# A change to a kernel

A Trainium2 kernel in raw Bass. Each change is traced through the code before it is run; then its result is given, and at the end why.

## The inputs

From the reference program:

~~~python
kernel_name = 'mk_adj_preln_d2_adj_r2_4a706d'
_drawn_inputs = setup_inputs
def setup_inputs(seed: int=0):
    np.random.seed(seed)
    _w = jnp.asarray
    def _rec_inputs():
        import jax
        import jax.numpy as jnp
        _gk = jax.random.key(seed)
        x = -0.0002928 + 1 * jax.random.normal(jax.random.fold_in(_gk, 1), (32, 256, 256), jnp.float32)
        _a = jax.random.bernoulli(jax.random.fold_in(_gk, 2), 0.015625, (32, 256, 256))
        _a = jnp.logical_or(_a, jnp.swapaxes(_a, -1, -2))
        _a = jnp.logical_or(_a, jnp.eye(256, dtype=bool))
        adj = _a.astype(jnp.int32)
        return (x, adj)
    x, adj = _rec_inputs()
    def _L0_gnn_setup():
        import jax, jax.numpy as jnp
        import numpy as np
        ALPHA = 0.2
        def _leaky(x):
            return jnp.where(x >= 0, x, ALPHA * x)
        key = jax.random.key(seed)
        k1, k2, k3, k4 = jax.random.split(key, 4)
        B, N, F_in, F_out = (4, 1024, 256, 256)
        h = jax.random.normal(k1, (B, N, F_in), dtype=jnp.float32)
        W = jax.random.normal(k2, (F_in, F_out), dtype=jnp.float32) * 0.05
        a = jax.random.normal(k3, (2 * F_out, 1), dtype=jnp.float32) * 0.05
        adj = jax.random.randint(k4, (B, N, N), 0, 2, dtype=jnp.int32)
        return {'h': h, 'W': W, 'a': a, 'adj': adj}
    _L0_gnn_all = _L0_gnn_setup()
    _L0_gnn_in = {k: v for k, v in _L0_gnn_all.items() if k in ('W', 'a')}
    del _L0_gnn_all
    def _L1_gnn_setup():
        import jax, jax.numpy as jnp
        import numpy as np
        B, N, H, NH = (8, 512, 256, 8)
        DK = H // NH
        key = jax.random.key(seed)
        ks = jax.random.split(key, 6)
        x = jax.random.normal(ks[0], (B, N, H), dtype=jnp.float32)
        adj = jax.random.randint(ks[1], (B, N, N), 0, 2, dtype=jnp.int32)
        adj = jnp.maximum(adj, jnp.eye(N, dtype=jnp.int32)[None])
        s = 1.0 / np.sqrt(H)
        Wq = jax.random.normal(ks[2], (H, H), dtype=jnp.float32) * s
        Wk = jax.random.normal(ks[3], (H, H), dtype=jnp.float32) * s
        Wv = jax.random.normal(ks[4], (H, H), dtype=jnp.float32) * s
        Wg = jax.random.normal(ks[5], (H, 2 * H), dtype=jnp.float32) * (1.0 / np.sqrt(2 * H))
        bg = jnp.zeros((H,), dtype=jnp.float32)
        return {'x': x, 'adj': adj, 'Wq': Wq, 'Wk': Wk, 'Wv': Wv, 'Wg': Wg, 'bg': bg}
    _L1_gnn_all = _L1_gnn_setup()
    _L1_gnn_in = {k: v for k, v in _L1_gnn_all.items() if k in ('Wq', 'Wk', 'Wv', 'Wg', 'bg')}
    del _L1_gnn_all
    return {'x': x, 'adj': adj, 'L0_gnn_W': _L0_gnn_in['W'], 'L0_gnn_a': _L0_gnn_in['a'], 'L1_gnn_Wq': _L1_gnn_in['Wq'], 'L1_gnn_Wk': _L1_gnn_in['Wk'], 'L1_gnn_Wv': _L1_gnn_in['Wv'], 'L1_gnn_Wg': _L1_gnn_in['Wg'], 'L1_gnn_bg': _L1_gnn_in['bg']}
def setup_inputs(seed=0):
    import zlib
    import numpy as np
    out = dict(_drawn_inputs(seed))
    spreads = {'L1_gnn_bg': (0.0, 0.539)}
    factors = {}
    for name, (base, spread) in spreads.items():
        noise = np.random.default_rng([zlib.crc32(name.encode()), seed]).standard_normal(out[name].shape)
        drawn = base * np.exp(spread * noise) if base else spread * noise
        out[name] = jnp.asarray(drawn.astype(out[name].dtype))
    for name, factor in factors.items():
        out[name] = (out[name] * factor).astype(out[name].dtype)
    return out
~~~

## The kernel

This version passes the check below. Parts that the changes do not touch are left out, as marked.

~~~python
import concourse.bass as bass
from concourse import mybir
from contextlib import ExitStack
def gnn_kernel(nc: bass.Bass, x, adj, w0, a0, wq, wk, wv, wg, bg, out):
    f32, f32r, bf16, i32 = mybir.dt.float32, mybir.dt.float32r, mybir.dt.bfloat16, mybir.dt.int32
    ALU = mybir.AluOpType
    ACT = mybir.ActivationFunctionType
    B, N, F = x.shape
    P = 128
    NH = 8
    DK = F // NH
    PAIRS = B // 2
    T = 2 * N // P
    NT = 2 * N
    FT = F // P
    HG = P // DK
    UN = 2 * NH
    NEG = -1e30
    BIG = 3e38
    SLOPE = 0.2
    EPS = 1e-5
    EMAX = 1e18
# ... lines 23 to 29 stand in the diff
    ctx = ExitStack()
    with ctx:
        def sb(name, shape, dt):
            return ctx.enter_context(nc.sbuf_tensor(name, shape, dt))
# ... lines 34 to 37 left out
        ident = sb("ident", [P, P], f32)
        identb = sb("identb", [P, P], bf16)
        ones = sb("ones", [P, DK], f32)
        w0h, w0l = sb("w0h", [P, FT, F + 2], f32r), sb("w0l", [P, FT, F + 2], f32r)
        wqh, wql = sb("wqh", [P, FT, F], f32r), sb("wql", [P, FT, F], f32r)
        wkh, wkl = sb("wkh", [P, FT, F], f32r), sb("wkl", [P, FT, F], f32r)
        wvh, wvl = sb("wvh", [P, FT, F], f32r), sb("wvl", [P, FT, F], f32r)
        wgh, wgl = sb("wgh", [P, 2 * FT, F], f32r), sb("wgl", [P, 2 * FT, F], f32r)
        nbg = sb("nbg", [P, FT], f32)
        eps = sb("eps", [P, 1], f32)
        tiny = sb("tiny", [1, 64], f32)
        X = sb("X", [P, T, F], f32)
        ADJ = sb("ADJ", [P, T, N], i32)
        CL = sb("CL", [P, T, N], bf16)
        M0 = sb("M0", [P, T, N], bf16)
        M1 = [sb(f"M1_{k}", [P, T, N], bf16) for k in range(2)]
        MN = [sb(f"MN_{k}", [P, T, N], bf16) for k in range(2)]
        XN = sb("XN", [P, T, F], f32)
# ... lines 56 to 61 stand in the diff
        PRQl = sb("PRQl", [P, FT, NT], f32)
        QS = [sb(f"QS_{k}", [P, NH, NT], f32r) for k in range(2)]
        KS = [sb(f"KS_{k}", [P, NH, NT], f32r) for k in range(2)]
        V = [sb(f"V_{k}", [P, T, F], f32) for k in range(2)]
        bst = sb("bst", [P, T, 6], f32)
# ... lines 67 to 70 left out
        ngm = sb("ngm", [P, T], f32)
        rs0 = sb("rs0", [P, T], f32)
        ri0 = sb("ri0", [P, T], f32)
        NM = sb("NM", [P, T, NH], f32)
# ... lines 75 to 77 left out
        C = sb("C", [P, FT, NT], f32)
        Ch, Cl = sb("Ch", [P, FT, NT], f32r), sb("Cl", [P, FT, NT], f32r)
        D = sb("D", [P, FT, NT], f32)
        G = sb("G", [P, FT, NT], f32)
        PR = [[WH[:, :, :].rearrange("p t f -> p (t f)")[:, 0:FT * NT].rearrange("p (f n) -> p f n", f=FT), PRQl[:, :, :]],
# ... lines 83 to 85 left out
        G0, G1, S0, S1, T0, T1, BC, BR = [bank(n) for n in ("G0", "G1", "S0", "S1", "T0", "T1", "BC", "BR")]
        SB, TB = [S0, S1], [T0, T1]
        c_made, w_in, a_in, wa_made, w_tr, w_hi, w_lo, ks_ones, bg_neg = [
            sem(n) for n in ("c_made", "w_in", "a_in", "wa_made", "w_tr", "w_hi", "w_lo", "ks_ones", "bg_neg")]
        x_in, adj_in, out_done = sem("x_in"), sem("adj_in"), sem("out_done")
        stacked = sems("stacked", 2)
        max_in = sems("max_in", 2)
        ln_bst, ln_mv, ln_log, ln_rstd, ln_xn = [sems(n, 2) for n in ("ln_bst", "ln_mv", "ln_log", "ln_rstd", "ln_xn")]
        h_t, h_hi, h_lo = sems("h_t", 4), sems("h_hi", 4), sems("h_lo", 4)
        xn_sub = sem("xn_sub")
        adj_cut, mn_made, adj_t, clt_made, m0_made, m1_made = [
            sem(n) for n in ("adj_cut", "mn_made", "adj_t", "clt_made", "m0_made", "m1_made")]
        wh_mm, wh_out, sib_t, e0_max, e0_nm, e0_ngm, e0_add, e0_leaky, e0_exp, e0_rinv, wh_norm = [
            sem(n) for n in ("wh_mm", "wh_out", "sib_t", "e0_max", "e0_nm", "e0_ngm", "e0_add", "e0_leaky", "e0_exp", "e0_rinv", "wh_norm")]
        hp_mm, hp_relu, hp_x, x1_made = [sem(n) for n in ("hp_mm", "hp_relu", "hp_x", "x1_made")]
        qk_mm, qk_hi, qk_lo = sem("qk_mm"), sem("qk_hi"), sem("qk_lo")
        v_mm, v_out = sem("v_mm"), sem("v_out")
        s_mm, s_max = sems("s_mm", 4), sems("s_max", 4)
        m_t, m_hi, m_lo = sem("m_t"), sem("m_hi"), sem("m_lo")
        st_mm, p_exp = sems("st_mm", 4), sems("p_exp", 4)
        pv_mm = sem("pv_mm")
        r_log, r_inv, c_made_, c_hi, c_lo, d_sub, d_made = [
            sem(n) for n in ("r_log", "r_inv", "c_out", "c_hi", "c_lo", "d_sub", "d_made")]
        z_mm, z_exp = sem("z_mm"), sem("z_exp")
        g_cut, g_log, g_made, gd_made, r_made = [sem(n) for n in ("g_cut", "g_log", "g_made", "gd_made", "r_made")]
        r_t, fin = sem("r_t"), sem("fin")
        def count(pair, k=1, per=1):
# ... lines 113 to 117 left out
        def after(eng, s, pair, k=1, per=1):
            value = count(pair, k, per)
            if value is not None:
                eng.wait_ge(s, value)
        slot = [0]
# ... lines 123 to 141 left out
        def prev(pair, n=1):
            return pair[0], pair[1] - n
# ... lines 144 to 148 left out
        def _(sp):
# ... lines 150 to 152 left out
            sp.dma_start(WH[:, 0:2, 0:F], w0.rearrange("(f p) o -> p f o", p=P)).then_inc(a_in, 16)
            sp.dma_start(E0[:, 2:4, :], a0.rearrange("(j o) u -> u j o", j=2).broadcast_to([P, 2, F])).then_inc(a_in, 16)
            for name, w in (("wq", wq), ("wk", wk), ("wv", wv)):
                sp.dma_start(stage[name], w.rearrange("(f p) c -> p f c", p=P)).then_inc(w_in, 16)
            sp.dma_start(G[:, :, :], wg.rearrange("(f p) c -> p f c", p=P)).then_inc(w_in, 16)
            with nc.allow_non_contiguous_dma(reason="256 numbers, once"):
                sp.dma_start(rstd[:, 0:2], bg.rearrange("(f p) -> p f", p=P)).then_inc(a_in, 16)
# ... lines 160 to 166 stand in the diff
                                sp.dma_start(dst[par][j * DK:(j + 1) * DK, g:NH:HG, :].bitcast(f32),
                                             PR[n][part][g * DK:(g + 1) * DK, :, :]).then_inc(stacked[n], 16)
            def maximum_rows(a, pair, par):
                after(sp, m_hi, pair, a + 1, 2)
                sp.dma_start(QS[par][KR:KR + 1, :, a * N:(a + 1) * N].bitcast(f32), MH[:, :].bitcast(f32)).then_inc(max_in[a], 16)
                after(sp, m_lo, pair, a + 1, 2)
                sp.dma_start(QS[par][KR + 1:KR + 2, :, a * N:(a + 1) * N].bitcast(f32), ML[:, :].bitcast(f32)).then_inc(max_in[a], 16)
            def body(i, par, A, Bs, Cs, more):
                b, c = prev(i), prev(i, 2)
                if A and more:
                    after(sp, adj_cut, i)
                    after(sp, mn_made, i)
                    sp.dma_start(ADJ[:, :, :], adj_v[pair_index(prev(i, -1))]).then_inc(adj_in, 16)
                if Bs:
                    maximum_rows(0, b, 1 - par)
                if Cs:
# ... lines 183 to 189 stand in the diff
                if Bs:
                    maximum_rows(1, b, 1 - par)
                if A:
# ... lines 193 to 195 left out
            sp.wait_ge(out_done, 2 * 16 * PAIRS)
        @block.gpsimd
        def _(pool):
# ... lines 199 to 225 left out
            def body(i, par, A, Bs, Cs, more):
# ... lines 227 to 231 left out
                if A:
                    after(pool, e0_max, i)
                    pool.tensor_tensor(E0[:, :, :], E0[:, :, :], over(WH[:, :, F + 1:F + 2], N), ALU.add).then_inc(e0_add, 1)
# ... lines 235 to 249 stand in the diff
            pipeline(pool, body)
        @block.scalar
        def _(act):
# ... lines 253 to 264 left out
            def inv_std(k, pair):
                after(act, ln_mv[k], pair)
                act.activation(rstd[:, :], mv[:, :, 1], ACT.Ln, bias=eps[:, 0:1]).then_inc(ln_log[k], 1)
                after(act, ln_log[k], pair)
                act.activation(rstd[:, :], rstd[:, :], ACT.Exp, scale=-0.5).then_inc(ln_rstd[k], 1)
            def relu_hi(layer, pair, dst, banks):
                for f in range(FT):
                    after(act, h_t[2 * layer + f], pair)
                    act.activation(dst[:, f, :], banks[f][:, :], ACT.Relu).then_inc(h_hi[2 * layer + f], 1)
            def exps(u, pair):
                unit(act, st_mm, pair, u)
                if u >= PTS:
                    after(act, pv_mm, pair, (u - PTS) // 4 + 1, 4)
                else:
                    after(act, pv_mm, prev(pair), (max(w for w in range(UN) if w % PTS == u)) // 4 + 1, 4)
                act.activation(PT[u % PTS][:, :], TB[u % 2][:, :], ACT.Exp, scale=SCALE).then_inc(p_exp[u % 4], 1)
            def inv_sum(a, pair):
                after(act, pv_mm, pair, 2 * a + 2, 4)
                after(act, c_made_, pair if a else prev(pair), 1 if a else 2, 2)
                act.activation(RI[:, :, :].rearrange("p f n -> p (f n)"), BR[:, :], ACT.Ln).then_inc(r_log, 1)
                after(act, r_log, pair, a + 1, 2)
                act.activation(RI[:, :, :], RI[:, :, :], ACT.Exp, scale=-1.0).then_inc(r_inv, 1)
# ... lines 287 to 363 stand in the diff
            for k in range(2):
                last = dve.memset(KS[k][KR:KM, :, :].bitcast(f32), 1.0)
            last.then_inc(ks_ones, 1)
# ... lines 367 to 372 left out
            for n, (ps, hi, lo) in enumerate(((S0, wqh, wql), (S1, wkh, wkl), (T0, wvh, wvl))):
                dve.wait_ge(w_hi, n + 1)
                dve.tensor_tensor(lo[:, :, :].rearrange("p f o -> p (f o)"), ps[:, :],
                                  hi[:, :, :].rearrange("p f o -> p (f o)").bitcast(f32), ALU.subtract).then_inc(w_lo, 1)
            for n, ps in enumerate((BC, BR)):
                dve.wait_ge(w_hi, 4 + n)
                dve.tensor_tensor(wgl[:, 2 * n:2 * n + 2, :].rearrange("p f o -> p (f o)"), ps[:, :],
                                  wgh[:, 2 * n:2 * n + 2, :].rearrange("p f o -> p (f o)").bitcast(f32), ALU.subtract).then_inc(w_lo, 1)
            dve.wait_ge(w_hi, 6)
# ... lines 382 to 390 stand in the diff
                    last = dve.bn_aggr(mv[:, t, :], bst[:, t, :])
                last.then_inc(ln_mv[k], 1)
            def relu_lo(layer, pair, dst, hi, banks):
                for f in range(FT):
                    after(dve, h_hi[2 * layer + f], pair)
                    dve.scalar_tensor_tensor(out=dst[:, f, :], in0=banks[f][:, :], scalar=0.0, in1=hi[:, f, :].bitcast(f32),
                                             op0=ALU.max, op1=ALU.subtract).then_inc(h_lo[2 * layer + f], 1)
            def score_max(u, pair, par):
                a, h = u // NH, u % NH
                if u == 0:
                    after_apart(dve, of_unit(s_mm, pair, u), (m_t, prev(pair), 2, 2))
                else:
                    after_apart(dve, of_unit(s_mm, pair, u))
                for t in range(2):
                    ps = SB[u % 2][:, t * N:(t + 1) * N]
                    last = dve.tensor_tensor_reduce(out=ps, in0=ps, in1=MN[par][:, 2 * a + t, :],
                                                    scale=-1.0, scalar=BIG, op0=ALU.add, op1=ALU.min,
                                                    accum_out=NM[:, 2 * a + t, h:h + 1])
                last.then_inc(s_max[u % 4], 1)
            def max_parts(a, pair, ps):
                after(dve, m_t, pair, a + 1, 2)
                after(dve, max_in[1 - a], pair if a else prev(pair), 32, 32)
                dve.tensor_copy(MH[:, :], ps[0:NH, 0:N]).then_inc(m_hi, 1)
                after(dve, m_hi, pair, a + 1, 2)
                dve.tensor_tensor(ML[:, :], ps[0:NH, 0:N], MH[:, :].bitcast(f32), ALU.subtract).then_inc(m_lo, 1)
            def attention_out(a, pair):
# ... lines 417 to 456 stand in the diff
                    dve.scalar_tensor_tensor(out=nm0[:, :], in0=mx0[:, :], scalar=-1.0, in1=WH[:, :, F + 1], op0=ALU.mult,
                                             op1=ALU.subtract).then_inc(e0_nm, 1)
# ... lines 459 to 516 stand in the diff
            pe.wait_ge(c_made, 6)
            srcs = ((16, S0, XN[:, 0:2, :]), (32, S1, XN[:, 2:4, :]), (48, T0, E0[:, 0:2, :]),
                    (64, BC, G[:, :, 0:F]), (64, BR, G[:, :, F:2 * F]))
            pe.wait_ge(w_in, 64)
            for _, ps, src in srcs:
                for f in range(FT):
                    for o in range(FT):
                        last = pe.transpose(ps[:, f * F + o * P:f * F + (o + 1) * P], src[:, o, f * P:(f + 1) * P], ident[:, :])
# ... lines 525 to 544 stand in the diff
                    unit(pe, s_max, prev(pair), UN + u - 2)
                for t in range(2):
                    last = pe.matmul(SB[u % 2][:, t * N:(t + 1) * N], QS[par][0:KR, h, a * N + t * P:a * N + (t + 1) * P],
                                     KS[par][0:KR, h, a * N:(a + 1) * N], start=True, stop=True)
                last.then_inc(s_mm[u % 4], 1)
            def scores_t(u, pair, par):
# ... lines 551 to 558 left out
                ps = TB[u % 2]
# ... lines 560 to 565 left out
            def weighted(g, pair, par):
                a, o = g // 2, g % 2
                if o == 0:
                    if a == 0:
                        after(pe, z_exp, prev(pair), 2, 2)
                    else:
                        after(pe, c_made_, pair, 1, 2)
                for rhs_ones in (False, True):
                    ps = BR if rhs_ones else BC
                    for t in range(2):
                        for k in range(HG):
                            u = 4 * g + k
                            if t == 0 and not rhs_ones:
                                unit(pe, p_exp, pair, u)
                            lhs = ones[:, :] if rhs_ones else V[par][:, 2 * a + t, o * P + k * DK:o * P + (k + 1) * DK]
# ... lines 581 to 606 stand in the diff
                    after(pe, adj_cut, i)
# ... lines 608 to 668 stand in the diff
                    after(pe, wh_norm, i)
                    for a in range(2):
# ... lines 671 to 716 stand in the diff
    import numpy as _np
    import concourse.bacc as _bacc
    from concourse import mybir as _mybir
# ... lines 720 to 731 left out
~~~

## The check

Each version is built for the chip and then run in the instruction-level simulator with its race detector on. The run must end, and the outputs must be finite and agree with the reference within bounds. A version can fail by a data race, a semaphore race, a deadlock, NaN or inf, wrong values, a read of memory that it has not written, or a refusal by the build. The simulator fills memory that was never written with NaN and refuses most reads of bytes that still belong to an earlier tile.

## Change 1, to the kernel above

~~~diff
--- before.py
+++ after.py
@@ -23,7 +23,7 @@
     SCALE = float(DK) ** -0.5
     KR = 3 * DK
     KM = KR + 2
-    PTS = 8
+    PTS = 6
     x_v = x.rearrange("(n a) (i p) c -> n p (a i) c", a=2, p=P)
     adj_v = adj.rearrange("(n a) (i p) c -> n p (a i) c", a=2, p=P)
     out_v = out.rearrange("(n a) (i p) c -> n p (a i) c", a=2, p=P)
@@ -56,6 +56,7 @@
         HTh, HTl = sb("HTh", [P, FT, NT], f32r), sb("HTl", [P, FT, NT], f32r)
         WH = sb("WH", [P, T, F + 2], f32)
         E0 = sb("E0", [P, T, N], f32)
+        OUT = sb("OUT", [P, T, F], f32)
         X1 = [sb(f"X1_{k}", [P, T, F], f32) for k in range(2)]
         H2h = [sb(f"H2h_{k}", [P, FT, NT], f32r) for k in range(2)]
         H2l = [sb(f"H2l_{k}", [P, FT, NT], f32r) for k in range(2)]
@@ -160,7 +161,7 @@
             def stack(n, pair, par):
                 dst, rows = ((QS, (0, 0, 1)), (KS, (0, 1, 0)))[n]
                 for part in (0, 1):
-                    after(sp, (qk_hi, qk_lo)[part], pair, 3 + n, 4)
+                    after(sp, (qk_hi, qk_lo)[part], pair, 2 * n + 2, 4)
                     for j in range(3):
                         if rows[j] == part:
                             for g in range(HG):
@@ -183,7 +184,7 @@
                     for h in range(2):
                         after(sp, fin, c, h + 1, 2)
                         sp.dma_start(out_v[pair_index(c)][:, 2 * h:2 * h + 2, :],
-                                     X1[par][:, 2 * h:2 * h + 2, :]).then_inc(out_done, 16)
+                                     OUT[:, 2 * h:2 * h + 2, :]).then_inc(out_done, 16)
                 if A and more:
                     after(sp, hp_x, i, 2, 2)
                     sp.dma_start(X[:, :, :], x_v[pair_index(prev(i, -1))]).then_inc(x_in, 16)
@@ -235,15 +236,10 @@
                     after(pool, e0_rinv, i)
                     pool.tensor_tensor(WH[:, :, 0:F], WH[:, :, 0:F], over(ri0[:, :].rearrange("p (t u) -> p t u", u=1), F),
                                        ALU.mult).then_inc(wh_norm, 1)
-                if Cs:
-                    after(pool, d_made, c, 2, 2)
-                    after(pool, g_made, c)
-                    pool.tensor_tensor(D[:, :, :], D[:, :, :], G[:, :, :], ALU.mult).then_inc(gd_made, 1)
-                if A:
                     after(pool, x_in, i, 16, 16)
                     for h in range(2):
                         after(pool, hp_relu, i, h + 1, 2)
-                        s = X1[par][:, 2 * h:2 * h + 2, :]
+                        s = XN[:, 2 * h:2 * h + 2, :]
                         pool.tensor_tensor(s, s, X[:, 2 * h:2 * h + 2, :], ALU.add).then_inc(hp_x, 1)
                 if Bs:
                     split_c(0, b, 1 - par)
@@ -287,77 +283,87 @@
             def c_high(a, pair):
                 after(act, c_made_, pair, a + 1, 2)
                 act.activation(Ch[:, :, a * N:(a + 1) * N], C[:, :, a * N:(a + 1) * N], ACT.Copy).then_inc(c_hi, 1)
+            def gate_exp(o, pair):
+                after(act, z_mm, pair, o + 1, 2)
+                act.activation(G[:, o, :], (BC, BR)[o][:, :], ACT.Exp, bias=nbg[:, o:o + 1], scale=-1.0).then_inc(z_exp, 1)
+            def gate_log(o, pair):
+                after(act, g_cut, pair, o + 1, 2)
+                act.activation(G[:, o, :], G[:, o, :], ACT.Ln).then_inc(g_log, 1)
+            def gate_inv(o, pair):
+                after(act, g_log, pair, o + 1, 2)
+                act.activation(G[:, o, :], G[:, o, :], ACT.Exp, scale=-1.0).then_inc(g_made, 1)
+            def column_exps(pair):
+                after(act, e0_leaky, pair)
+                for t in range(T):
+                    last = act.activation(E0[:, t, :], E0[:, t, :], ACT.Exp, bias=ngm[:, t:t + 1], accum_out=rs0[:, t:t + 1])
+                last.then_inc(e0_exp, 1)
+            def product_out(t, pair):
+                after(act, wh_mm, pair, t + 1, 4)
+                act.activation(WH[:, t, :], (G1, G0)[t % 2][:, 0:F + 2], ACT.Copy).then_inc(wh_out, 1)
             def body(i, par, A, Bs, Cs, more):
                 b, c = prev(i), prev(i, 2)
                 if Cs:
-                    for u in range(NH, NH + 4):
+                    for u in range(NH, NH + 3):
                         exps(u, c)
                 if A:
                     inv_std(0, i)
                 if Cs:
-                    for u in range(NH + 4, UN):
+                    for u in range(NH + 3, UN):
                         exps(u, c)
                 if A:
                     relu_hi(0, i, HTh, (G0, G1))
+                if Cs:
+                    inv_sum(1, c)
+                if A:
                     after(act, adj_t, i)
                     act.activation(M1[par][:, :, :].rearrange("p t n -> p (t n)"), G0[:, :].bitcast(bf16), ACT.Copy).then_inc(clt_made, 1)
                 if Cs:
-                    inv_sum(1, c)
                     c_high(1, c)
                 if A:
                     for t in range(T):
-                        after(act, wh_mm, i, t + 1, 4)
-                        act.activation(WH[:, t, :], (G0, G1)[t % 2][:, 0:F + 2], ACT.Copy).then_inc(wh_out, 1)
-                if Cs:
-                    for o in range(FT):
-                        after(act, z_mm, c, o + 1, 2)
-                        act.activation(G[:, o, :], (BC, BR)[o][:, :], ACT.Exp, bias=nbg[:, o:o + 1], scale=-1.0).then_inc(z_exp, 1)
+                        product_out(t, i)
+                if Cs:
+                    gate_exp(0, c)
+                    gate_log(0, c)
+                    gate_inv(0, c)
+                if A:
+                    column_exps(i)
+                if Cs:
+                    gate_exp(1, c)
                 if Bs:
                     exps(0, b)
+                if Cs:
+                    gate_log(1, c)
+                if Bs:
                     exps(1, b)
-                if A:
-                    after(act, e0_leaky, i)
-                    for t in range(T):
-                        last = act.activation(E0[:, t, :], E0[:, t, :], ACT.Exp, bias=ngm[:, t:t + 1], accum_out=rs0[:, t:t + 1])
-                    last.then_inc(e0_exp, 1)
+                if Cs:
+                    gate_inv(1, c)
                 if Bs:
                     exps(2, b)
-                if Cs:
-                    after(act, g_cut, c)
-                    act.activation(G[:, :, :], G[:, :, :], ACT.Ln).then_inc(g_log, 1)
-                if Bs:
                     exps(3, b)
-                if Cs:
-                    after(act, g_log, c)
-                    act.activation(G[:, :, :], G[:, :, :], ACT.Exp, scale=-1.0).then_inc(g_made, 1)
-                if A:
-                    if Bs:
-                        exps(4, b)
-                    after(act, out_done, c, 32, 32)
+                if A:
                     for h in range(2):
                         after(act, hp_mm, i, h + 1, 2)
-                        act.activation(X1[par][:, 2 * h:2 * h + 2, :].rearrange("p t f -> p (t f)"), (G1, G0)[h][:, :], ACT.Relu,
+                        act.activation(XN[:, 2 * h:2 * h + 2, :].rearrange("p t f -> p (t f)"), (G0, G1)[h][:, :], ACT.Relu,
                                        scale=1.0 - SLOPE).then_inc(hp_relu, 1)
-                    if Bs:
-                        for u in range(5, NH):
-                            exps(u, b)
-                    inv_std(1, i)
-                elif Bs:
+                if Bs:
                     for u in range(4, NH):
                         exps(u, b)
+                if A:
+                    inv_std(1, i)
+                    relu_hi(1, i, H2h[par], (G0, G1))
                 if Bs:
                     inv_sum(0, b)
-                    c_high(0, b)
-                if A:
-                    relu_hi(1, i, H2h[par], (G1, G0))
-                    for n, kind in enumerate((0, 1, "v", "v", 2, 3)):
-                        ps = (G0, G1)[n % 2]
-                        if kind == "v":
-                            after(act, v_mm, i, n - 1, 2)
-                            act.activation(V[par][:, 2 * n - 4:2 * n - 2, :].rearrange("p t f -> p (t f)"), ps[:, :], ACT.Copy).then_inc(v_out, 1)
-                        else:
-                            after(act, qk_mm, i, kind + 1, 4)
-                            act.activation(PR[kind % 2][0][:, kind // 2, :].bitcast(f32r), ps[:, :], ACT.Copy).then_inc(qk_hi, 1)
+                for n in range(4):
+                    if A:
+                        after(act, qk_mm, i, n + 1, 4)
+                        act.activation(PR[n // 2][0][:, n % 2, :].bitcast(f32r), (G0, G1)[n % 2][:, :], ACT.Copy).then_inc(qk_hi, 1)
+                    if n == 0 and Bs:
+                        c_high(0, b)
+                if A:
+                    for n in range(2):
+                        after(act, v_mm, i, n + 1, 2)
+                        act.activation(V[par][:, 2 * n:2 * n + 2, :].rearrange("p t f -> p (t f)"), (G0, G1)[n][:, :], ACT.Copy).then_inc(v_out, 1)
             pipeline(act, body)
         @block.vector
         def _(dve):
@@ -382,9 +388,11 @@
             dve.wait_ge(wa_made, 4)
             dve.tensor_tensor(w0l[:, :, :], WH[:, 0:2, :], w0h[:, :, :].bitcast(f32), ALU.subtract).then_inc(w_lo, 1)
             dve.wait_ge(bg_neg, 1)
-            def stats(k, src, pair):
-                for t in range(T):
+            def stats(k, src, pair, tiles):
+                for t in tiles:
                     last = dve.bn_stats(bst[:, t, :], src[:, t, :])
+                if t < T - 1:
+                    return
                 last.then_inc(ln_bst[k], 1)
                 after_apart(dve, (ln_bst[k], pair), (ln_xn[1 - k], pair if k else prev(pair)))
                 for t in range(T):
@@ -417,40 +425,59 @@
                 after(dve, r_inv, pair, a + 1, 2)
                 after(dve, z_mm, prev(pair), 2, 2)
                 if a == 0:
-                    after(dve, r_made, prev(pair))
+                    after(dve, r_made, prev(pair), 2, 2)
                     after(dve, c_lo, prev(pair), 2, 2)
                 dve.tensor_tensor(C[:, :, a * N:(a + 1) * N], BC[:, :].rearrange("p (f n) -> p f n", f=FT), RI[:, :, :],
                                   ALU.mult).then_inc(c_made_, 1)
+            def gate_cut(o, pair):
+                after(dve, z_exp, pair, o + 1, 2)
+                dve.tensor_scalar(G[:, o, :], G[:, o, :], EMAX, 1.0, ALU.min, ALU.add).then_inc(g_cut, 1)
+            def mix(o, pair):
+                after(dve, d_made, pair, 2, 2)
+                after(dve, g_made, pair, o + 1, 2)
+                dve.tensor_tensor(D[:, o, :], D[:, o, :], G[:, o, :], ALU.mult).then_inc(gd_made, 1)
+                after(dve, gd_made, pair, o + 1, 2)
+                dve.tensor_tensor(D[:, o, :], D[:, o, :], C[:, o, :], ALU.add).then_inc(r_made, 1)
+            def output(h, pair, par):
+                after(dve, r_t, pair, h + 1, 2)
+                if h == 0:
+                    after(dve, out_done, prev(pair), 32, 32)
+                dve.tensor_tensor(OUT[:, 2 * h:2 * h + 2, :].rearrange("p t f -> p (t f)"), (G0, G1)[h][:, :],
+                                  X1[par][:, 2 * h:2 * h + 2, :].rearrange("p t f -> p (t f)"), ALU.add).then_inc(fin, 1)
+            def residual(h, pair, par):
+                after(dve, hp_x, pair, h + 1, 2)
+                dve.scalar_tensor_tensor(out=X1[par][:, 2 * h:2 * h + 2, :].rearrange("p t f -> p (t f)"), in0=(G0, G1)[h][:, :],
+                                         scalar=SLOPE, in1=XN[:, 2 * h:2 * h + 2, :].rearrange("p t f -> p (t f)"),
+                                         op0=ALU.mult, op1=ALU.add).then_inc(x1_made, 1)
             def body(i, par, A, Bs, Cs, more):
                 b, c = prev(i), prev(i, 2)
-                if A:
+                bp = 1 - par
+                if A:
+                    after(dve, x_in, i, 16, 16)
+                    stats(0, X, i, range(T))
                     after(dve, adj_in, i, 16, 16)
                     after(dve, adj_t, b)
                     dve.tensor_scalar(CL[:, :, :], ADJ[:, :, :], 1.0, -1.0, ALU.min, ALU.max).then_inc(adj_cut, 1)
                     for u in range(UN - 4, UN):
                         unit(dve, s_max, c, u)
                     dve.tensor_scalar(MN[par][:, :, :], ADJ[:, :, :], 0.0, NEG, ALU.is_equal, ALU.mult).then_inc(mn_made, 1)
-                    after(dve, x_in, i, 16, 16)
-                    stats(0, X, i)
-                if Bs:
-                    after(dve, mn_made, b)
-                    for u in range(0, NH):
-                        score_max(u, b, 1 - par)
-                if A:
                     relu_lo(0, i, HTl, HTh, (G0, G1))
+                if Cs:
+                    attention_out(1, c)
+                if A:
                     after(dve, clt_made, i)
                     dve.tensor_scalar(M0[:, :, :], M1[par][:, :, :], 0.0, NEG, ALU.is_le, ALU.mult).then_inc(m0_made, 1)
-                if Cs:
-                    attention_out(1, c)
-                if Bs:
-                    max_parts(0, b, G1)
+                if Bs:
+                    after(dve, mn_made, b)
+                    for u in range(0, 4):
+                        score_max(u, b, bp)
                 if A:
                     after(dve, m0_made, i)
                     dve.tensor_scalar(M1[par][:, :, :], M1[par][:, :, :], 0.0, NEG, ALU.is_equal, ALU.mult).then_inc(m1_made, 1)
                     after_apart(dve, (sib_t, i))
                     for t in range(T):
                         a = t // 2
-                        last = dve.tensor_tensor_reduce(out=E0[:, t, :], in0=G0[:, a * N:(a + 1) * N], in1=M0[:, t, :], scale=1.0,
+                        last = dve.tensor_tensor_reduce(out=E0[:, t, :], in0=G1[:, a * N:(a + 1) * N], in1=M0[:, t, :], scale=1.0,
                                                         scalar=-BIG, op0=ALU.add, op1=ALU.max, accum_out=mx0[:, t:t + 1])
                     last.then_inc(e0_max, 1)
                     after(dve, e0_max, i)
@@ -459,58 +486,61 @@
                     after(dve, e0_nm, i)
                     dve.scalar_tensor_tensor(out=ngm[:, :], in0=nm0[:, :], scalar=SLOPE, in1=nm0[:, :], op0=ALU.mult,
                                              op1=ALU.min).then_inc(e0_ngm, 1)
+                if Bs:
+                    for u in range(4, NH):
+                        score_max(u, b, bp)
+                if A:
                     after(dve, e0_ngm, i)
                     after(dve, e0_add, i)
                     e0 = E0[:, :, :].rearrange("p t n -> p (t n)")
                     dve.scalar_tensor_tensor(out=e0, in0=e0, scalar=SLOPE, in1=e0, op0=ALU.mult, op1=ALU.max).then_inc(e0_leaky, 1)
-                if Cs:
-                    after(dve, z_exp, c, 2, 2)
-                    dve.tensor_scalar(G[:, :, :], G[:, :, :], EMAX, 1.0, ALU.min, ALU.add).then_inc(g_cut, 1)
-                if Bs:
-                    for u in (NH, NH + 1, NH + 2):
-                        score_max(u, b, 1 - par)
+                if Bs:
+                    max_parts(0, b, S0)
+                if Cs:
+                    gate_cut(0, c)
+                    mix(0, c)
                 if A:
                     after(dve, e0_exp, i)
                     dve.reciprocal(ri0[:, :], rs0[:, :]).then_inc(e0_rinv, 1)
-                if Bs:
-                    score_max(NH + 3, b, 1 - par)
-                if Cs:
-                    after(dve, gd_made, c)
-                    dve.tensor_tensor(D[:, :, :], D[:, :, :], C[:, :, :], ALU.add).then_inc(r_made, 1)
-                    for h in range(2):
-                        after(dve, r_t, c, h + 1, 2)
-                        s = X1[par][:, 2 * h:2 * h + 2, :].rearrange("p t f -> p (t f)")
-                        dve.tensor_tensor(s, (G1, G0)[h][:, :], s, ALU.add).then_inc(fin, 1)
-                if A:
-                    for h in range(2):
-                        after(dve, hp_x, i, h + 1, 2)
-                        s = X1[par][:, 2 * h:2 * h + 2, :].rearrange("p t f -> p (t f)")
-                        dve.scalar_tensor_tensor(out=s, in0=(G1, G0)[h][:, :], scalar=SLOPE, in1=s, op0=ALU.mult,
-                                                 op1=ALU.add).then_inc(x1_made, 1)
+                if Cs:
+                    gate_cut(1, c)
+                if Bs:
+                    for u in range(NH, NH + 4):
+                        score_max(u, b, bp)
+                if Cs:
+                    mix(1, c)
+                    output(0, c, par)
+                    output(1, c, par)
+                if Bs:
+                    score_max(NH + 4, b, bp)
+                    score_max(NH + 5, b, bp)
+                if A:
+                    residual(0, i, par)
+                    after(dve, x1_made, i, 1, 2)
+                    stats(1, X1[par], i, (0, 1))
+                    residual(1, i, par)
                     after(dve, x1_made, i, 2, 2)
-                    stats(1, X1[par], i)
-                if Bs:
-                    score_max(NH + 4, b, 1 - par)
-                    score_max(NH + 5, b, 1 - par)
-                if A:
-                    after(dve, h_t[1], i)
+                    stats(1, X1[par], i, (2, 3))
+                if Bs:
+                    score_max(NH + 6, b, bp)
+                if A:
                     after(dve, ln_rstd[1], i)
                     for t in range(T):
                         last = dve.tensor_scalar(XN[:, t, :], X1[par][:, t, :], mv[:, t, 0:1], rstd[:, t:t + 1], ALU.subtract, ALU.mult)
                     last.then_inc(ln_xn[1], 1)
                 if Bs:
-                    score_max(NH + 6, b, 1 - par)
-                    score_max(NH + 7, b, 1 - par)
-                    attention_out(0, b)
-                if A:
-                    relu_lo(1, i, H2l[par], H2h[par], (G1, G0))
-                if Bs:
-                    max_parts(1, b, G1)
-                if A:
-                    for u in range(4):
+                    score_max(NH + 7, b, bp)
+                if A:
+                    relu_lo(1, i, H2l[par], H2h[par], (G0, G1))
+                if Bs:
+                    max_parts(1, b, S0)
+                for u in range(4):
+                    if A:
                         after(dve, qk_hi, i, u + 1, 4)
-                        dve.tensor_tensor(PR[u % 2][1][:, u // 2, :].bitcast(f32r), (G0, G1)[u % 2][:, :],
-                                          PR[u % 2][0][:, u // 2, :], ALU.subtract).then_inc(qk_lo, 1)
+                        dve.tensor_tensor(PR[u // 2][1][:, u % 2, :].bitcast(f32r), (G0, G1)[u % 2][:, :],
+                                          PR[u // 2][0][:, u % 2, :], ALU.subtract).then_inc(qk_lo, 1)
+                    if u == 0 and Bs:
+                        attention_out(0, b)
             pipeline(dve, body)
         @block.tensor
         def _(pe):
@@ -525,20 +555,28 @@
                 last.then_inc(w_tr, 1)
             pe.wait_ge(w_lo, 6)
             pe.wait_ge(ks_ones, 1)
-            def split(ps, lh, ll, rh, rl, first, end):
-                pe.matmul(ps, lh, rh, start=first, stop=False)
-                pe.matmul(ps, lh, rl, start=False, stop=False)
-                return pe.matmul(ps, ll, rh, start=False, stop=end)
-            def feature_transposes(layer, banks):
-                for f in range(FT):
-                    for t in range(T):
-                        last = pe.transpose(banks[f][:, t * P:(t + 1) * P], XN[:, t, f * P:(f + 1) * P], ident[:, :])
-                    last.then_inc(h_t[2 * layer + f], 1)
+            def split(ps, tiles, first, end, lo_ready=None):
+                late = 3 if lo_ready is None or lo_ready[0] == "rhs" else 1
+                early, later = ((0, 2), (1, 2)) if late == 3 else ((0, 2), (0, 3)), (0, 3) if late == 3 else (1, 2)
+                for n, tile in enumerate(tiles):
+                    for m, (l, r) in enumerate(early):
+                        pe.matmul(ps, tile[l], tile[r], start=first and n == 0 and m == 0, stop=False)
+                if lo_ready is not None:
+                    lo_ready[1]()
+                for n, tile in enumerate(tiles):
+                    last = pe.matmul(ps, tile[later[0]], tile[later[1]], start=False, stop=end and n == len(tiles) - 1)
+                return last
+            def feature_transposes(layer, f, ps):
+                for t in range(T):
+                    last = pe.transpose(ps[:, t * P:(t + 1) * P], XN[:, t, f * P:(f + 1) * P], ident[:, :])
+                last.then_inc(h_t[2 * layer + f], 1)
             def scores(u, pair, par):
                 a, h = u // NH, u % NH
                 if u == 0:
                     for s in stacked:
                         after(pe, s, pair, 192, 192)
+                if u % NH == 0:
+                    after(pe, m_lo, pair if u else prev(pair), 1 if u else 2, 2)
                 if u >= 2:
                     unit(pe, s_max, pair, u - 2)
                 else:
@@ -581,26 +619,36 @@
                             last = pe.matmul(ps[k * DK:(k + 1) * DK, o * N:(o + 1) * N], lhs, PT[u % PTS][:, t * N:(t + 1) * N],
                                              start=(t == 0), stop=(t == 1))
                 last.then_inc(pv_mm, 1)
-            def max_transposes(a, pair, ps):
+            def max_transposes(a, pair):
                 for u in range(NH * a + 4, NH * a + NH):
                     unit(pe, s_max, pair, u)
                 for t in range(2):
-                    last = pe.transpose(ps[0:NH, t * P:(t + 1) * P], NM[:, 2 * a + t, :], ident[:, :])
+                    last = pe.transpose(S0[0:NH, t * P:(t + 1) * P], NM[:, 2 * a + t, :], ident[:, :])
                 last.then_inc(m_t, 1)
+            def gate(o, half, par, lo_ready=None):
+                hi, lo = (H2h[par], H2l[par]) if half == "x" else (Ch, Cl)
+                k = FT if half == "x" else 0
+                return split((BC, BR)[o][:, :], [(wgh[:, f + k, o * P:(o + 1) * P], wgl[:, f + k, o * P:(o + 1) * P],
+                                                  hi[:, f, :], lo[:, f, :]) for f in range(FT)],
+                             half == "x", half == "c", lo_ready)
+            def products(t, pair):
+                s = slice(t * P, (t + 1) * P)
+                split((G1, G0)[t % 2][:, 0:F + 2], [(HTh[:, f, s], HTl[:, f, s], w0h[:, f, :], w0l[:, f, :]) for f in range(FT)],
+                      True, True).then_inc(wh_mm, 1)
             def body(i, par, A, Bs, Cs, more):
                 b, c = prev(i), prev(i, 2)
-                for n in range(NH + 2):
-                    if Cs and n < NH:
-                        scores_t(NH + n, c, par)
-                    if Bs and n >= 2:
-                        scores(n - 2, b, 1 - par)
-                    if Cs and n == 5:
-                        after(pe, v_out, c, 2, 2)
-                        weighted(2, c, par)
+                bp = 1 - par
+                if Cs:
+                    for u in range(NH, UN):
+                        scores_t(u, c, par)
+                        if u == NH + 5:
+                            after(pe, v_out, c, 2, 2)
+                            weighted(2, c, par)
                 if A:
                     after(pe, ln_xn[0], i)
-                    after(pe, qk_lo, b, 4, 4)
-                    feature_transposes(0, (G0, G1))
+                    for f in range(FT):
+                        after(pe, v_out, b, f + 1, 2)
+                        feature_transposes(0, f, (G0, G1)[f])
                 if Cs:
                     weighted(3, c, par)
                 if A:
@@ -608,61 +656,59 @@
                     after(pe, h_lo[0], i)
                     for t in range(T):
                         for j in range(2):
-                            slot = ((t // 2) * 2 + j) * N + (t % 2) * P
-                            last = pe.transpose(G0[:, :].bitcast(bf16)[:, slot:slot + P], CL[:, t, j * P:(j + 1) * P], identb[:, :])
+                            at = ((t // 2) * 2 + j) * N + (t % 2) * P
+                            last = pe.transpose(G0[:, :].bitcast(bf16)[:, at:at + P], CL[:, t, j * P:(j + 1) * P], identb[:, :])
                     last.then_inc(adj_t, 1)
-                    after(pe, h_lo[1], i)
-                if Bs:
-                    if not A:
-                        after(pe, qk_lo, b, 4, 4)
-                    max_transposes(0, b, G1)
-                if A:
-                    after(pe, clt_made, i)
-                    for t in range(T):
-                        if t == 1 and Bs:
-                            after(pe, m_lo, b, 1, 2)
-                        if t >= 2:
+                for t in range(T):
+                    if A:
+                        if t == 0:
+                            after(pe, h_lo[1], i)
+                        elif t == 1:
+                            after(pe, clt_made, i)
+                        else:
                             after(pe, wh_out, i, t - 1, 4)
-                        for f in range(FT):
-                            last = split((G0, G1)[t % 2][:, 0:F + 2], HTh[:, f, t * P:(t + 1) * P], HTl[:, f, t * P:(t + 1) * P],
-                                         w0h[:, f, :], w0l[:, f, :], f == 0, f == FT - 1)
-                        last.then_inc(wh_mm, 1)
+                        products(t, i)
+                    if Bs:
+                        scores(t, b, bp)
+                if A:
                     for t in range(T):
                         after(pe, wh_out, i, max(t + 1, 3), 4)
-                        last = pe.transpose(G0[:, t * P:(t + 1) * P], WH[:, t, F:F + 1].broadcast_to([P, P]), ident[:, :])
+                        last = pe.transpose(G1[:, t * P:(t + 1) * P], WH[:, t, F:F + 1].broadcast_to([P, P]), ident[:, :])
                     last.then_inc(sib_t, 1)
+                if Bs:
+                    scores(4, b, bp)
+                    scores(5, b, bp)
                 if Cs:
                     after(pe, c_made_, c, 2, 2)
-                    def gate(o, half):
-                        hi, lo = (H2h[par], H2l[par]) if half == "x" else (Ch, Cl)
-                        for f in range(FT):
-                            k = f + (FT if half == "x" else 0)
-                            last = split((BC, BR)[o][:, :], wgh[:, k, o * P:(o + 1) * P], wgl[:, k, o * P:(o + 1) * P],
-                                         hi[:, f, :], lo[:, f, :], half == "x" and f == 0, half == "c" and f == FT - 1)
-                        return last
-                    gate(0, "x")
-                    gate(1, "x")
-                    after(pe, c_lo, c, 2, 2)
-                    gate(0, "c").then_inc(z_mm, 1)
-                    gate(1, "c").then_inc(z_mm, 1)
+                    gate(0, "x", par)
+                if Bs:
+                    scores(6, b, bp)
+                    scores(7, b, bp)
+                if Cs:
+                    after(pe, c_hi, c, 2, 2)
+                    gate(0, "c", par, ("rhs", lambda: after(pe, c_lo, c, 2, 2))).then_inc(z_mm, 1)
+                if Bs:
+                    max_transposes(0, b)
+                if Cs:
+                    gate(1, "x", par)
+                    gate(1, "c", par).then_inc(z_mm, 1)
                 if Bs:
                     for n in range(4):
-                        scores_t(n, b, 1 - par)
-                        scores(NH + n, b, 1 - par)
+                        scores_t(n, b, bp)
+                        scores(NH + n, b, bp)
                     after(pe, v_out, b, 2, 2)
-                    weighted(0, b, 1 - par)
-                if Cs:
-                    after(pe, r_made, c)
-                    if A:
-                        after(pe, wh_out, i, 4, 4)
-                    elif Bs:
-                        after(pe, m_lo, b, 1, 2)
+                    weighted(0, b, bp)
+                if Cs:
                     for h in range(2):
-                        if h == 1 and A:
+                        if h == 0:
+                            after(pe, r_made, c, 2, 2)
+                            if A:
+                                after(pe, wh_out, i, 4, 4)
+                        elif A:
                             after(pe, e0_max, i)
                         for t in (2 * h, 2 * h + 1):
                             for f in range(FT):
-                                last = pe.transpose((G1, G0)[h][:, (t % 2) * F + f * P:(t % 2) * F + (f + 1) * P],
+                                last = pe.transpose((G0, G1)[h][:, (t % 2) * F + f * P:(t % 2) * F + (f + 1) * P],
                                                     D[:, f, t * P:(t + 1) * P], ident[:, :])
                         last.then_inc(r_t, 1)
                 if A:
@@ -671,46 +717,41 @@
                         after(pe, fin, c, a + 1, 2)
                         for t in range(2):
                             for j in range(2):
-                                last = pe.matmul((G1, G0)[a][:, t * F:(t + 1) * F], E0[:, 2 * a + j, t * P:(t + 1) * P],
+                                last = pe.matmul((G0, G1)[a][:, t * F:(t + 1) * F], E0[:, 2 * a + j, t * P:(t + 1) * P],
                                                  WH[:, 2 * a + j, 0:F], start=(j == 0), stop=(j == 1))
                         last.then_inc(hp_mm, 1)
                 if Bs:
                     for n in range(4, NH):
-                        scores_t(n, b, 1 - par)
-                        scores(NH + n, b, 1 - par)
-                    weighted(1, b, 1 - par)
+                        scores_t(n, b, bp)
+                        scores(NH + n, b, bp)
+                    weighted(1, b, bp)
                 if A:
                     after(pe, ln_xn[1], i)
-                    after(pe, x1_made, i, 2, 2)
-                    feature_transposes(1, (G1, G0))
-                    after(pe, h_lo[2], i)
-                if Bs:
-                    if not A:
-                        after(pe, fin, c, 1, 2)
-                    max_transposes(1, b, G1)
-                if A:
-                    after(pe, h_lo[3], i)
-                    for n, kind in enumerate((0, 1, "v", "v", 2, 3)):
-                        ps = (G0, G1)[n % 2]
-                        if kind == 1 and Bs:
-                            after(pe, m_lo, b, 2, 2)
-                        if n in (2, 3):
+                    for f in range(FT):
+                        after(pe, x1_made, i, f + 1, 2)
+                        feature_transposes(1, f, (G0, G1)[f])
+                if Bs:
+                    max_transposes(1, b)
+                if A:
+                    after(pe, h_hi[2], i)
+                    after(pe, h_hi[3], i)
+                    for n in range(4):
+                        ps, o = (G0, G1)[n % 2], n % 2
+                        if n < 2:
+                            after(pe, h_lo[2 + n], i)
+                        else:
                             after(pe, qk_lo, i, n - 1, 4)
-                        if n in (4, 5):
-                            after(pe, v_out, i, n - 3, 2)
-                        if kind == "v":
-                            for t in (2 * n - 4, 2 * n - 3):
-                                for f in range(FT):
-                                    last = split(ps[:, (t % 2) * F:(t % 2 + 1) * F], H2h[par][:, f, t * P:(t + 1) * P],
-                                                 H2l[par][:, f, t * P:(t + 1) * P], wvh[:, f, :], wvl[:, f, :], f == 0, f == FT - 1)
-                            last.then_inc(v_mm, 1)
-                        else:
-                            o = kind // 2
-                            wh_, wl_ = ((wqh, wql), (wkh, wkl))[kind % 2]
-                            for f in range(FT):
-                                last = split(ps[:, :], wh_[:, f, o * P:(o + 1) * P], wl_[:, f, o * P:(o + 1) * P],
-                                             H2h[par][:, f, :], H2l[par][:, f, :], f == 0, f == FT - 1)
-                            last.then_inc(qk_mm, 1)
+                        wh_, wl_ = ((wqh, wql), (wkh, wkl))[n // 2]
+                        split(ps[:, :], [(wh_[:, f, o * P:(o + 1) * P], wl_[:, f, o * P:(o + 1) * P], H2h[par][:, f, :], H2l[par][:, f, :])
+                                         for f in range(FT)], True, True,
+                              ("rhs", lambda: after(pe, h_lo[3], i)) if n == 0 else None).then_inc(qk_mm, 1)
+                    for n in range(2):
+                        after(pe, qk_lo, i, n + 3, 4)
+                        for t in (2 * n, 2 * n + 1):
+                            s = slice(t * P, (t + 1) * P)
+                            last = split((G0, G1)[n][:, (t % 2) * F:(t % 2 + 1) * F],
+                                         [(H2h[par][:, f, s], H2l[par][:, f, s], wvh[:, f, :], wvl[:, f, :]) for f in range(FT)], True, True)
+                        last.then_inc(v_mm, 1)
             pipeline(pe, body)
 _INS = ["x", "adj", "L0_gnn_W", "L0_gnn_a", "L1_gnn_Wq", "L1_gnn_Wk", "L1_gnn_Wv", "L1_gnn_Wg", "L1_gnn_bg"]
 def kernel(**inputs):
~~~

### Trace

1. Hunks in order. `PTS` 8→6 touches the `PT` slots. `OUT` is new. SP: `stack` thresholds become `2 * n + 2`, and the store source becomes `OUT`. Pool: the D·G product is dropped, and the residual add goes to `XN`. ACT: new helpers and order, G0/G1 roles swapped, Q,K,V order. DVE: `stats` takes tiles, the gate is done per half, `output` and `residual` are added, max rows come from S0. PE: new `split`, scores moved behind `products`, gate interleaved, maxima in S0, QKV reordered.

2. Space. `OUT` is 4·256·4 = 4096 B per partition. A `PT` slot spans 2N = 512 columns; at 4 bytes, two fewer slots free 4096 B. The `PT` dtype is in a left-out line. Growth is at most 4 KiB and probably zero; the total cannot be formed.

3. PT ring of 6. `exps(6)` reuses slot 0 and waits pv_mm 1. `exps(10)` reuses slot 4 (u=4, group 1) and waits 2. `exps(14)` reuses slot 2 (u=8, group 2) and waits 3. PE runs `weighted(2, c, par)` after u=13 and before `scores_t(14)`, so no cycle forms. Across pairs, u=0..3 last held 12..15 (wait 4), and u=4,5 held 10,11 (wait 3). Both are right.

4. `split`. The comma binds loosest, so late=3 gives early ((0,2),(1,2)) and later (0,3): hi·hi, lo·hi, hi·lo. `start` is set only at n=0, m=0. For Q n=0, both `h_hi` waits precede the early matmuls, and `h_lo[3]` is waited before the late ones. For the gate, `c_hi` comes first and `c_lo` in the callback. In the V bank the second column group clears bits only after the first group is complete, and the data stay. The values hold.

5. G0/G1 over a middle trip. Layer 0 transposes wait `v_out` of b, 1 then 2. `adj_t` goes to G0 after `h_lo[0]`. Product 0 is in G1 after `h_lo[1]`, product 1 in G0 after `clt_made`, and products 2 and 3 wait `wh_out` 1 and 2. ACT reads `(G1, G0)[t % 2]`, which matches. Sibling transposes use G1 from wh_out 3, and DVE reads G1. Output transposes use G0 after wh_out 4 and G1 after `e0_max`. `hp_mm` waits `fin` 1 and 2. Layer 1 waits `x1_made` 1 and 2. K waits `qk_lo` 1 and 2, V waits 3 and 4. No bank is reused early.

6. S0. `max_transposes(0)` waits s_max for 4..7, and `scores(8)` waits `m_lo` 1. `max_transposes(1)` waits 12..15, and the next `scores(0)` waits m_lo 2. Closed.

7. Could the new order deadlock? ACT stops in `gate_log(0)` until `gate_cut(0)`. On DVE that follows `e0_leaky` and `max_parts(0)`. `e0_leaky` needs Pool's add, not `column_exps`. `max_parts(0)` needs m_t, behind gate 0 on PE, which needs c_hi and c_lo; ACT issued `c_high(1, c)` earlier. `mix(0)` needs `gate_inv(0)`, which precedes `column_exps`. Then `e0_exp` releases the reciprocal. Later, ACT's `c_high(0)` waits `attention_out(0)`, which follows `qk_lo` 1, and ACT's first qk copy is already issued. No cycle appears.

8. `XN` as relu destination. ACT writes after `hp_mm`, behind the layer 0 transposes in PE's program order, which matmuls complete in. Pool adds after `hp_relu`, DVE reads after `hp_x`, and DVE overwrites after `ln_rstd[1]`. That chain also replaces the removed `h_t[1]` wait.

9. `OUT`: `output(0)` waits out_done 32 of the previous pair, and both stores wait `fin`. X1[par] is read by `output` before `residual`, with `fin`→`hp_mm`→`hp_x` in between. Counts of r_made, z_exp, g_cut, g_log and g_made are two per pair with per=2 in the visible waits. `D` reuse is decided by left-out Pool lines.

10. Moved scores: what did they carry? Before, PE opened the trip with `scores(0, b)`, whose u == 0 branch waits 192 on both `stacked` semaphores, ahead of every product. Now PE issues `products(0, i)` and only afterwards `scores(0, b, bp)`. Who depended on that wait? `PR[0][0]` is `WH[:, :, :]...[:, 0:FT * NT]`, the first 1024 of 1032 words, so row t=0 (words 0..257) lies inside. SP's stack of Q-high for pair b reads `PR[n][part]` by DMA; `stacked[0]` tells that these reads ended.

11. The new writer is ACT: `after(act, wh_mm, pair, t + 1, 4)`, then `WH[:, 0, :]` is written. wh_mm 1 comes from product 0. Before it, PE waits ln_xn[0], v_out b, h_lo, p_exp of c, adj_cut and clt_made. `v_out` b follows qk_lo 4 but no DMA. The x and adj loads for i and the maximum rows of c were issued before the stack of b, so they say nothing about it. ACT's printed body waits no `stacked`. DVE's printed path to h_lo waits none either.

12. Could another path close it? Pool's layer 0 normalisation and `PR[1]` are left out. If `XN` held K-low, Pool would need `stacked[1]`; whether it also waits `stacked[0]` is not visible. The Trainium skill's DMA page says completion is not FIFO per issuing engine and that only the full count shows completion. On the printed lines, nothing orders the WH write after the DMA read.

13. E0 is safe in the same trip: DVE writes it after `sib_t`, behind `scores(0)`. `PRQl` is rewritten at the trip's end, also behind it. Only WH row 0 is exposed by the move; row 1 follows too, because product 1 is behind `scores(0)` on PE and so already covered.

14. Forecast: arithmetic, banks and waits otherwise hold, and no deadlock is found. The one printed opening is `product_out(0, i)` overwriting WH while pair b's Q-high stack DMAs may still read it, from the second pair on. A left-out Pool wait might close it, which keeps the chance of a pass considerable. A data race is the first failure expected.

Verdict before the run: it fails with a data race (chance of passing: 46 in 100).

### Result

The version failed with a data race.

~~~text
RaceCondition: Single-core race (core 0)
WRITE(WH) without proper synchronization with prior op READ(WH) that updates stacked0 to 80, but this WRITE only waited on stacked0 >= 0. The prior op is SDMA packets on HWDGE queue of SP (qSPDynamicHW) engines 0,1,2,3,4,5,6,7,8,9,10,11,12,13,14,15 (#15 on engine 0).
Prior Instruction I-71 :  SP DMACopy out=[dt.float32@QS_0_set+131072:[[4096, 32], [2048, 2], [1, 512]]] in=[dt.float32@WH_set:[[1032, 32], [512, 2], [1, 512]]] queue=qSPDynamicHW mode=Copy oob_is_err=True cce_op=AluOpType.bypass single_packet=False ant_dge_precooked=False  update:S[stacked0]+=16
Current Instruction I-658 : ACT Activation wait:S[wh_mm]>=5 out=[dt.float32@WH_set:[[1032, 128], [1, 258]]] in=[dt.float32@G1_set:[[512, 128], [1, 258]], 0, 1, 0] func=ActivationFunctionType.Copy  update:S[wh_out]++1
~~~

## Trying a fix

Steps 10 and 11 found it: I-71 is the Q-high stack's read of `WH`, I-658 (`wh_mm`>=5) is the second pair's `product_out(0)`, with `stacked0` unwaited. That write needs the previous pair's full 192; waiting on ACT leaves `products(0)` ahead of `scores(0)`.

~~~diff
--- before.py
+++ after.py
@@ -299,4 +299,6 @@
                 last.then_inc(e0_exp, 1)
             def product_out(t, pair):
+                if t == 0:
+                    after(act, stacked[0], prev(pair), 192, 192)
                 after(act, wh_mm, pair, t + 1, 4)
                 act.activation(WH[:, t, :], (G1, G0)[t % 2][:, 0:F + 2], ACT.Copy).then_inc(wh_out, 1)
~~~

Twelve DMAs of 16 make the 192, so the write follows every Q-stack read. The stack is issued at the end of the earlier trip and needs nothing from this one, so no cycle appears. Its next increments follow `qk_hi`, hence this wait. The later rows come behind it on ACT. No space changes. The remaining risk is a fault hidden behind this one, likely in a left-out Pool line or a `PR[1]` buffer. Chance of passing: 83 in 100.

The patched version passed the check.

The patched version passed in the simulator; it was not run on a chip. The run bears out the missing ACT wait and shows no second fault. The patch cures the fault; `products(0)` keeps its place, and only the copy out of the bank gives up its overlap with the Q stack. PE could wait before `products(0, i)` instead. That SP issues the stack at the end of the trip rests on left-out lines.

## Why change 1 failed

The rule that decides the case is that a compute engine's write to bytes that a DMA on an HWDGE queue (here SP's) reads must follow that DMA's completion, which the full count of its semaphore shows, by its own wait or by one it inherits. It rests on the message and on the DMA page of the Trainium skill, by which only the full count shows that every engine's share has completed.

In the passing kernel, `scores(0, b)` with its wait for 192 stood in PE's queue before the layer 0 transposes, and ACT inherited it through `wh_mm`. On a chip the order is equally open: late copies could stack new `WH` words as Q. How often that happens was not measured.

The trace in hindsight. The forecast before the run was right, by the real cause. Steps 10 and 11 decided it. The result settles step 12's doubt: no left-out Pool wait covered the Q stack.

Step 10 is false in "PE opened the trip with `scores(0, b)`": the old loop issues it at n = 2, after three `scores_t` when Cs holds, though still before every product. Step 11 is false in placing `clt_made` before product 0 ("and clt_made"): at t == 0 PE waits `h_lo[1]`, and `clt_made` is waited at t == 1. Neither changes the finding.

Step 2's total and step 9's `D` reuse rested on left-out lines. The trace named no second fault, and the patched version showed none.

To carry over. When an instruction that carries a DMA wait is moved behind others, list which engines inherited that wait through its engine's semaphores. Check each of their writes to bytes the DMA reads, and each of their reads and writes of bytes it writes, including views under another name such as `PR[0][0]` in `WH`.
